# A change to a kernel

A Trainium2 kernel in raw Bass. Each change is traced through the code before it is run; then its result is given, and at the end why.

## The inputs

From the reference program:

~~~python
kernel_name = 'mk_macaron_d1_jaxref_r8_867f2d'
_drawn_inputs = setup_inputs
def setup_inputs(seed: int=0):
    np.random.seed(seed)
    _w = jnp.asarray
    def _L0_attn_setup():
        import jax, jax.numpy as jnp
        import numpy as np
        B, L, D = (2, 256, 128)
        H, HD = (16, 64)
        LD = 32
        key = jax.random.key(seed)
        ks = jax.random.split(key, 6)
        s = lambda fan_in: 1.0 / np.sqrt(fan_in)
        x_bld = jax.random.normal(ks[0], (B, L, D), dtype=jnp.float32)
        Wq = jax.random.normal(ks[1], (D, H, HD), dtype=jnp.float32) * s(D)
        Wkv_down = jax.random.normal(ks[2], (D, LD), dtype=jnp.float32) * s(D)
        Wk_up = jax.random.normal(ks[3], (LD, H, HD), dtype=jnp.float32) * s(LD)
        Wv_up = jax.random.normal(ks[4], (LD, H, HD), dtype=jnp.float32) * s(LD)
        Wout = jax.random.normal(ks[5], (H, HD, D), dtype=jnp.float32) * s(H * HD)
        return {'x_bld': x_bld, 'Wq': Wq, 'Wkv_down': Wkv_down, 'Wk_up': Wk_up, 'Wv_up': Wv_up, 'Wout': Wout}
    _L0_attn_in = _L0_attn_setup()
    def _L0_ffn_setup():
        import jax, jax.numpy as jnp
        import numpy as np
        INT4_QMAX = 7.0
        def simulate_quantize_int4(w):
            scale = jnp.max(jnp.abs(w)) / INT4_QMAX
            q = jnp.clip(jnp.round(w / scale), -8.0, 7.0)
            return q * scale
        key = jax.random.key(seed)
        k_x, k_w, k_bias, k_a, k_b = jax.random.split(key, 5)
        d_in, features, rank = (128, 128, 16)
        x = jax.random.normal(k_x, (4, 1024, d_in), dtype=jnp.float32)
        kernel = jax.random.normal(k_w, (d_in, features), dtype=jnp.float32)
        bias = jax.random.normal(k_bias, (features,), dtype=jnp.float32)
        a = jax.random.normal(k_a, (d_in, rank), dtype=jnp.float32) * (1.0 / np.sqrt(d_in))
        b = jax.random.normal(k_b, (rank, features), dtype=jnp.float32) * 0.01
        return {'x': x, 'kernel': kernel, 'bias': bias, 'a': a, 'b': b}
    _L0_ffn_in = _L0_ffn_setup()
    _d = {'L0_attn_x_bld': _L0_attn_in['x_bld'], 'L0_attn_Wq': _L0_attn_in['Wq'], 'L0_attn_Wkv_down': _L0_attn_in['Wkv_down'], 'L0_attn_Wk_up': _L0_attn_in['Wk_up'], 'L0_attn_Wv_up': _L0_attn_in['Wv_up'], 'L0_attn_Wout': _L0_attn_in['Wout'], 'L0_ffn_kernel': _L0_ffn_in['kernel'], 'L0_ffn_bias': _L0_ffn_in['bias'], 'L0_ffn_a': _L0_ffn_in['a'], 'L0_ffn_b': _L0_ffn_in['b']}
    _x0 = _d['L0_attn_x_bld']
    _d['L0_attn_x_bld'] = jax.random.normal(jax.random.fold_in(jax.random.key(seed), 1), (16, 512, 128), dtype=_x0.dtype)
    del _x0
    return _d
def setup_inputs(seed=0):
    import zlib
    import numpy as np
    out = dict(_drawn_inputs(seed))
    spreads = {}
    factors = {'L0_ffn_a': 8.0, 'L0_ffn_b': 8.0}
    for name, (base, spread) in spreads.items():
        noise = np.random.default_rng([zlib.crc32(name.encode()), seed]).standard_normal(out[name].shape)
        drawn = base * np.exp(spread * noise) if base else spread * noise
        out[name] = jnp.asarray(drawn.astype(out[name].dtype))
    for name, factor in factors.items():
        out[name] = (out[name] * factor).astype(out[name].dtype)
    return out
~~~

## The kernel

This version passes the check below. Parts that the changes do not touch are left out, as marked.

~~~python
from contextlib import ExitStack
import concourse.bass as bass
from concourse import mybir
F32 = mybir.dt.float32
F32R = mybir.dt.float32r
ALU = mybir.AluOpType
ACT = mybir.ActivationFunctionType
AX = mybir.AxisListType
P = 128
B, L, D = 16, 512, 128
H, HD, LD = 16, 64, 32
RANK = 16
TT = L // P
HG = P // LD
G = H // HG
EPS = 1e-5
# ... lines 17 to 37 stand in the diff
           + [(1, u) for u in HALF_UNITS[A_DELAY:]] + [(1, None)])
A_UNITS = len(A_ORDER)
MAX_T = [A_ORDER.index((half, None)) for half in range(2)]
LAST_OF_HALF = [max(v for v, (of, u) in enumerate(A_ORDER) if of == half and u) for half in range(2)]
# ... lines 42 to 50 stand in the diff
def wait_batch(eng, sem, t, off, per, k):
    if isinstance(t, int):
        if t * per + off * per + k > 0:
            eng.wait_ge(sem, t * per + off * per + k)
    else:
# ... lines 56 to 75 stand in the diff
TAIL_AT = [7, 10, 12]
# ... lines 77 to 96 left out
def macaron_block(nc, x, wq, wkv_down, wk_up, wv_up, wout, ffn_w, ffn_bias, ffn_a, ffn_b, out):
    ctx = ExitStack()
    with ctx:
        def sb(name, shape, dt=F32):
            return ctx.enter_context(nc.sbuf_tensor(name, shape, dt))
        def sem(name):
# ... lines 103 to 112 stand in the diff
        b_in = sb("b_in", [RANK, D])
        half_bias = sb("half_bias", [P, D])
        identity = sb("identity", [P, P])
# ... lines 116 to 118 left out
        wq_t = sb("wq_t", [P, H // 2, D])
# ... lines 120 to 150 left out
        xn = sb("xn", [P, TT, D])
        xn_t = sb("xn_t", [P, L])
        x_high = sb("x_high", [P, L], F32R)
# ... lines 154 to 177 stand in the diff
            if t == B - 1 and u >= WIDE_FROM:
                return wide_scores[(u - WIDE_FROM) % len(wide_scores)]
            return (score0, score1)[u % 2]
# ... lines 181 to 203 left out
        qh_made = sem("qh_made")
# ... lines 205 to 207 left out
        q_stacked = [[sem(f"q_stacked{half}{pair}") for pair in range(2)] for half in range(2)]
        keys_landed = sem("keys_landed")
        lat_landed = sem("lat_landed")
        a_full = sem("a_full")
        a_free = sem("a_free")
        max_made = sem("max_made")
        mask_made = sem("mask_made")
        mask_kept = sem("mask_kept")
# ... lines 216 to 222 stand in the diff
        y_free = sem("y_free")
# ... lines 224 to 239 left out
        def wait_batch_alone(eng, sem, t, off, per, k):
            wait_batch(eng, sem, t, off, per, k)
            eng.sem_inc(waits_passed, 1)
        def probs_of(s):
            return later_probs[s % TT - 1] if s % TT else first_probs[s // TT % 2]
        def stages(t):
            known = isinstance(t, int)
            return [not known or 0 <= t + off < B for off in (0, 1, 2, -1)]
        def is_first(t):
            return isinstance(t, int) and t == -2
        def front_bank(t, u):
            own = (score0, score1, y_bank, den_bank)
            return own[u - 3] if is_first(t) and 3 <= u < 3 + G else aux
# ... lines 253 to 268 stand in the diff
            sp.dma_start(ffn_in[:], ffn_w).then_inc(ffn_loaded, DMA)
            sp.dma_start(x_in[:, 0], x_tiles[0]).then_inc(x_loaded[0], DMA)
            bias = ffn_bias.rearrange("(o f) -> o f", o=1).broadcast_to([P, D])
            sp.dma_start(half_bias[:], bias).then_inc(bias_loaded, DMA)
# ... lines 273 to 276 left out
            ):
                sp.dma_start(dst, src).then_inc(late_loaded, DMA)
            def one_round(t, par):
                attend, top, prep, end = stages(t)
# ... lines 281 to 288 stand in the diff
                if top:
                    wait_batch_alone(sp, f_free, t, 1, F_UNITS, 9)
                    wait_batch_alone(sp, pv_done, t, -1, STEPS, STEPS)
                    sp.dma_start(lat[1 - par][:], lat_staged[:]).then_inc(lat_landed, DMA)
                if end:
                    wait_batch_alone(sp, x1_saved[1 - par], t, -1, *nth(1 - par))
                    wait_batch_alone(sp, t_free, t, -2, T_UNITS, 1)
                    sp.dma_start(x1_back[:], out_tiles[t - 1]).then_inc(x1_loaded, DMA)
                if not isinstance(t, int) or t + 3 < B:
                    wait_batch_alone(sp, f_normed, t, 1, 2, 1)
                    wait_batch_alone(sp, xb_made, t, 1, 1, 1)
                    sp.dma_start(x_in[:, 1 - par], x_tiles[t + 3]).then_inc(x_loaded[1 - par], DMA)
# ... lines 301 to 322 left out
            sp.wait_ge(out_stored, DMA * B)
            for saved in x1_saved:
                sp.wait_ge(saved, DMA * B // 2)
        @block.gpsimd
        def _(pool):
            nc.gpsimd.memset(identity[:], 0.0).then_inc(const_made, 1)
# ... lines 329 to 331 left out
            pool.wait_ge(const_made, 4)
# ... lines 333 to 370 stand in the diff
                    nc.gpsimd.memset(group_ones[:, of, of::G * TT], 1.0).then_inc(ones_made, 1)
                pool.wait_ge(ones_made, G * TT)
            def one_round(t, par):
                attend, top, prep, end = stages(t)
                front_at = FIRST_FRONT_AT if t == -1 else FRONT_AT
                def scale_and_bias(moments, per, off, mv, var, rstd, shift, chain, links, done):
                    wait_batch_alone(pool, moments, t, off, per, per)
                    nc.gpsimd.tensor_scalar(var, mv[:, :, 1], EPS, None, ALU.add).then_inc(chain, 1)
                    nc.gpsimd.tensor_scalar(shift[:, 0], mv[:, :, 0], -1.0, None, ALU.mult).then_inc(chain, 1)
# ... lines 380 to 383 left out
                def first_rstd(off):
                    wait_batch_alone(pool, f_moments, t, off, 2, 1)
                    nc.gpsimd.tensor_scalar(f_var[:, 0], f_mv[:, 0, :, 1], EPS, None, ALU.add).then_inc(f_pool, 1)
                    nc.gpsimd.tensor_scalar(first_shift[:, 0], f_mv[:, 0, :, 0], -1.0, None, ALU.mult).then_inc(f_pool, 1)
# ... lines 388 to 390 left out
                    nc.gpsimd.tensor_tensor(first_shift[:, 1], first_shift[:, 0], f_rstd[:, 0], ALU.mult).then_inc(f_rstd_made, 1)
                def close_y(i):
# ... lines 393 to 395 left out
                    nc.gpsimd.tensor_tensor(y_norm[:, :, tile], y_sb[:, :, tile], y_norm[:, :, tile],
                                            ALU.mult).then_inc(y_normed, 1)
# ... lines 398 to 404 stand in the diff
                    total = first_probs[g % 2][:, heads, j * P:L]
                    nc.gpsimd.tensor_tensor(total, total, later_probs[j - 1][:, heads], ALU.add).then_inc(added, 1)
# ... lines 407 to 413 left out
                def scale_y(g):
# ... lines 415 to 417 left out
                    nc.gpsimd.tensor_tensor(y_norm[:, g, :], y_sb[:, g, :], y_norm[:, g, :], ALU.mult).then_inc(y_normed, 1)
                for s in range(STEPS):
# ... lines 420 to 423 left out
                    for g in range(G):
                        if attend and end and s == SCALE_AT[g]:
                            scale_y(g)
                    if end and not attend and s == SCALE_AT[0]:
# ... lines 428 to 439 stand in the diff
                                       f_pool, 6, f_rstd_made)
                    if end and s == TAIL_AT[0] + 1:
# ... lines 442 to 444 left out
                    if is_first(t) and s == 0:
                        pool.wait_ge(w_dve, 3)
                        pool.wait_ge(bias_loaded, DMA)
                        nc.gpsimd.tensor_scalar(half_bias[:], half_bias[:], 0.5, None, ALU.mult).then_inc(const_made, 1)
# ... lines 449 to 464 left out
        def _(act):
            for dst, src in ((a_in[:], ffn_a), (b_in[:], ffn_b)):
                act.dma_start(dst, src).then_inc(ffn_loaded, DMA)
            for dst, src in (
                (wq_in[:], wq.rearrange("d h k -> d (h k)")),
                (wk_in[:], wk_up.rearrange("c h k -> c (h k)")),
# ... lines 471 to 480 stand in the diff
            act.wait_ge(x_loaded[0], DMA)
# ... lines 482 to 484 left out
            last.then_inc(f_normed, 1)
# ... lines 486 to 507 stand in the diff
                    wait_batch(act, y_normed, t, off - 1, G, g + 1)
                    nc.scalar.activation(y_sb[:, g, :], y_bank[:], ACT.Copy).then_inc(y_free, 1)
# ... lines 510 to 533 left out
                for s in range(STEPS):
# ... lines 535 to 538 left out
                    if end and s - 1 == TAIL_AT[1]:
                        wait_batch(act, t_full, t, -1, T_UNITS, 2)
                        nc.scalar.activation(xn3_t[:], aux[:], ACT.Copy).then_inc(t_free, 1)
                    if prep and s - 1 in front_at:
                        u = front_at.index(s - 1)
                        wait_batch(act, f_full, t, 2, F_UNITS, u + 1)
                        if u == 0:
                            nc.scalar.activation(xn_t[:], front_bank(t, u)[:], ACT.Copy).then_inc(f_free, 1)
# ... lines 547 to 549 left out
                        elif u == 2:
                            nc.scalar.activation(x_high[:], front_bank(t, u)[:], ACT.Copy).then_inc(xh_made, 1)
# ... lines 552 to 560 stand in the diff
                            nc.scalar.activation(lat_staged[:].rearrange("p i c -> p (i c)"), front_bank(t, u)[:, 0:TT * LD],
                                                 ACT.Copy).then_inc(f_free, 1)
# ... lines 563 to 583 left out
        def _(pe):
# ... lines 585 to 597 left out
            def query_products():
                pe.wait_ge(w_dve, 4)
                for j in range(H // 2):
                    for odd in range(2):
                        rows = slice(odd * HD, (odd + 1) * HD)
# ... lines 603 to 605 left out
            def value_products():
# ... lines 607 to 612 left out
                for j in range(H // 2):
                    for odd, o_bank in enumerate((y_bank, den_bank)):
                        rows = slice(odd * HD, (odd + 1) * HD)
                        e, g = (2 * j + odd) % HG, (2 * j + odd) // HG
                        last = nc.tensor.matmul(o_bank[e * LD:(e + 1) * LD, g * D:(g + 1) * D], wv_t[rows, j, :],
                                                wout_in[rows, j, :], start=True, stop=True)
                last.then_inc(w_pe, 1)
# ... lines 620 to 632 stand in the diff
                            pe.wait_ge(a_free, B * A_UNITS)
# ... lines 634 to 645 stand in the diff
                        wait_batch(pe, y_free, t, off, G, g)
                    for e in range(HG):
# ... lines 648 to 650 left out
                def weigh_ones(off, s):
# ... lines 652 to 657 left out
                        stay_busy_by_columns(BUSY[0])
# ... lines 659 to 665 stand in the diff
                                                    probs_of(s)[:, e, (i - j) * P:(i - j + 1) * P],
                                                    start=(g == 0 and j == DEN_PARTS[0] and i == j),
                                                    stop=(g == G - 1 and j == DEN_PARTS[-1] and i == TT - 1))
                    last.then_inc(den_done, 1)
                def max_unit(v):
                    half, unit = A_ORDER[v]
                    off, bank = 1, ring[v % RING]
                    if v == MAX_T[1]:
                        off = 0
# ... lines 675 to 705 stand in the diff
                    bank = front_bank(t, u)
# ... lines 707 to 710 left out
                    if is_first(t) and u == 4 + G:
                        pe.wait_ge(late_loaded, 5 * DMA)
# ... lines 713 to 743 left out
                def tail_waits(u):
# ... lines 745 to 748 left out
                    elif u == 0:
                        pe.wait_ge(f_free, F_UNITS * B)
# ... lines 751 to 763 stand in the diff
                        if attend:
# ... lines 765 to 849 left out
        def _(dve):
# ... lines 851 to 899 left out
            def keep_values():
# ... lines 901 to 903 left out
                for odd, o_bank in enumerate((y_bank, den_bank)):
                    for e in (odd, odd + 2):
                        rows = slice(e * LD, (e + 1) * LD)
                        last = nc.vector.tensor_copy(w_out[rows].rearrange("p g o -> p (g o)"), o_bank[rows, :])
                last.then_inc(w_dve, 1)
            def one_round(t, par):
                attend, top, prep, end = stages(t)
# ... lines 911 to 915 left out
                def moments(stats, mv, chain, per, k, off, done):
                    wait_batch_alone(dve, chain, t, off, per, k)
                    for i in range(TT):
                        last = nc.vector.bn_aggr(mv[:, i, :], stats[:, i, :])
                    last.then_inc(done, 1)
                def max_unit(v):
                    half, unit = A_ORDER[v]
                    off, bank = 1, ring[v % RING]
                    if v == MAX_T[1]:
                        off = 0
# ... lines 926 to 954 stand in the diff
                            nc.vector.tensor_tensor(total, total, later_probs[j - 1][:, heads], ALU.add).then_inc(added, 1)
                def next_statistics():
                    wait_batch(dve, x_loaded[1 - par], t, 3, *nth(1 - par))
# ... lines 958 to 995 left out
                for s in range(STEPS):
# ... lines 997 to 1033 left out
                        statistics(x2, t_stats, t_dve)
                        moments(t_stats, t_mv, t_dve, 1, 1, -1, t_moments)
# ... lines 1036 to 1042 stand in the diff
                        low = keys_staged[LD:2 * LD, :]
                        nc.vector.tensor_tensor(low, front_bank(t, 3 + G)[LD:2 * LD, :], low.bitcast(F32),
# ... lines 1045 to 1086 left out
~~~

## The check

Each version is built for the chip and then run in the instruction-level simulator with its race detector on. The run must end, and the outputs must be finite and agree with the reference within bounds. A version can fail by a data race, a semaphore race, a deadlock, NaN or inf, wrong values, a read of memory that it has not written, or a refusal by the build. The simulator fills memory that was never written with NaN and refuses most reads of bytes that still belong to an earlier tile.

## Change 1, to the kernel above

~~~diff
--- before.py
+++ after.py
@@ -17,21 +17,33 @@
 QMAX = 7.0
 ROUND = 1.5 * 2.0 ** 23
 KS = 3 * LD
-QUINT = 5
-MASK_ROWS = -(-P // QUINT)
-STEP_BITS = 26
+TRIO = 3
+HALF_TILE = P // 2
+SUB = L // HALF_TILE
+MASK_ROWS = -(-HALF_TILE // TRIO)
+STEP_BITS = 52
+CLEAR_BITS = 20
 KC = KS + MASK_ROWS
 KM = KC + 1
-KEY_BLOCKS = 8
-MASK_STEPS = 2 * QUINT + 8 + 2 * TT
-DIAG_BLOCK = [5, 6, 0, 4]
-PLAIN_BLOCK = [1, 2, 3, 7]
+REGION = 8
+STRIPS = REGION * (TT - 1) + 2 * TT + 2
+HIDDEN = [(REGION + 2) * j + 3 for j in range(TT)]
+SEEN = [slice(REGION * j + 2 * (1 - half), (REGION + 2) * j + 3 - half) for j in range(TT) for half in range(2)]
+OWN = [slice((REGION + 2) * j + 2, (REGION + 2) * j + 4) if half == 0 else slice(REGION * j, REGION * j + 2)
+       for j in range(TT) for half in range(2)]
+LATER = [slice(REGION * (TT - 1) + 2 * j + 2, REGION * (TT - 1) + 2 * j + 4) for j in range(TT - 1)]
+PLACES = [(0, REGION, 0, 2, 2, TT), (2, REGION + 2, 0, 2, 1, TT), (REGION + 2, REGION, 0, 0, 2, TT - 1),
+          (2 * REGION + 4, REGION, 2, 0, 2, TT - 2), (3 * REGION + 6, REGION, 4, 0, 2, TT - 3)]
+MASK_CHAIN = TRIO + 2 + 2 + TRIO + 1 + 2 + 1
+MASK_STEPS = MASK_CHAIN + 2 * 4
 F_UNITS = 9
 HALF = H // 2
 RING = 3
-MAX_TILES = HALF * TT
-HALF_UNITS = ([unit for h in (0, 4, 2, 6) for unit in (
-    [(h, 3)], [(h, 2), (h, 0)], [(h + 1, 3)], [(h + 1, 2), (h + 1, 0)], [(h, 1), (h + 1, 1)])])
+PAIRS = HALF // 2
+MAX_ROWS = PAIRS * SUB
+HALF_UNITS = ([unit for p in (0, 2) for unit in (
+    [(p, 7)], [(p, 6), (p, 0)], [(p, 5), (p, 1)], [(p, 4), (p, 2)],
+    [(p + 1, 7)], [(p + 1, 6), (p + 1, 0)], [(p + 1, 5), (p + 1, 1)], [(p + 1, 4), (p + 1, 2)], [(p, 3), (p + 1, 3)])])
 PAIR_UNITS = len(HALF_UNITS) // 2
 A_DELAY = 4
 A_ORDER = ([(0, u) for u in HALF_UNITS] + [(1, u) for u in HALF_UNITS[:A_DELAY]] + [(0, None)]
@@ -42,9 +54,9 @@
 T_UNITS = 3
 EARLY_MASKS = 2
 STEPS = G * TT
-SHARED = [L // (L - P * j) for j in range(TT)]
-SHARED = [n - n % 2 if n > 1 else 1 for n in SHARED]
-GROUP_SCORES = sum(HG // n for n in SHARED)
+PARTS_OF = [[None, (0, 1), (1, 1), (2, 1), (3, 1)], [None, (0, 2), (2, 2)], [None, (0, 4)], [None]]
+PART_AT = [[0, 1, 2, 3, 3], [0, 1, 2], [0, 2], [0]]
+GROUP_SCORES = sum(len(parts) for parts in PARTS_OF)
 SCORES = G * GROUP_SCORES
 DMA = 16
 Q_DMAS = 3 * HG // 2
@@ -56,20 +68,21 @@
         eng.wait_ge(sem, t * per + (off * per + k))
 def nth(par):
     return DMA // 2, DMA - DMA // 2 * par
-A_AT = [[], [0], [0, 3, 4, 5], [2], [0, 1, 2, 2, 4], [0, 4], [1], [2, 5], [1, 1, 2], [0, 2, 4, 5], [0, 2, 3, 5], [], [0, 2, 2, 3], [3, 5], [0, 0, 2, 5], [0, 0, 0, 3]]
-assert sum(len(at) for at in A_AT) == A_UNITS - 1 and len(A_AT) == STEPS
-FIRST_A_AT = [[], [0], [0, 3, 4, 5], [2], [0, 1, 2, 2, 4], [0, 4], [1], [2, 5], [1, 1, 2], [0, 2, 4, 5], [0, 2, 3, 5], [], [0, 2, 2, 3], [3, 5], [0, 0, 2, 5], [0, 0, 0, 3]]
+A_AT = [[], [0], [0, 3, 4, 5], [2], [0, 1, 2, 4], [0, 4], [1], [2, 5], [1, 1, 2], [0, 2, 4, 5], [0, 2, 3, 5], [], [0, 2, 3], [3, 5], [0, 0, 5], [0, 0, 3]]
+FIRST_A_AT = A_AT
 assert [sum(len(at) for at in table) for table in (A_AT, FIRST_A_AT)] == [A_UNITS - 1] * 2
-assert len(FIRST_A_AT) == STEPS
+assert len(A_AT) == len(FIRST_A_AT) == STEPS
 def units_at(t):
     return FIRST_A_AT if t == -1 else A_AT
 def units_of(t, s):
     table = units_at(t)
     first = sum(len(at) for at in table[:s])
     return list(range(first, first + len(table[s])))
-def score_unit(s, e):
+def score_unit(s, k):
     g, j = divmod(s, TT)
-    return g * GROUP_SCORES + sum(HG // n for n in SHARED[:j]) + e // SHARED[j]
+    return g * GROUP_SCORES + sum(len(parts) for parts in PARTS_OF[:j]) + k
+def scores_by(s):
+    return score_unit(s, len(PARTS_OF[s % TT]) - 1) + 1
 FRONT_AT = [0, 1, 4, 5, 8, 9, 11, 13, 14]
 FIRST_FRONT_AT = [0, 1, 4, 5, 8, 9, 11, 13, 14]
 MASK_AT = [1, 4, 7, 10]
@@ -103,10 +116,12 @@
             return ctx.enter_context(nc.semaphore(name))
         x_tiles = x.rearrange("b (i p) d -> b p i d", p=P)
         out_tiles = out.rearrange("b (i p) d -> b p i d", p=P)
-        wq_in = sb("wq_in", [P, H * HD])
-        wk_in = sb("wk_in", [LD, H * HD])
-        wv_in = sb("wv_in", [LD, H * HD])
-        wout_in = sb("wout_in", [P, H // 2, D])
+        y_sb = sb("y_sb", [P, G, L])
+        y_norm = sb("y_norm", [P, G, L])
+        wq_in = y_norm[:, 0:2].rearrange("p g l -> p (g l)")
+        wout_in = y_norm[:, 2:4].rearrange("p g (e o) -> p (g e) o", o=D)
+        wk_in = y_sb[0:LD, 0:2].rearrange("p g l -> p (g l)")
+        wv_in = y_sb[0:LD, 2:4].rearrange("p g l -> p (g l)")
         wkv3 = sb("wkv3", [P, 3, LD])
         ffn_in = sb("ffn_in", [P, D])
         a_in = sb("a_in", [P, RANK])
@@ -154,24 +169,22 @@
         x_low = sb("x_low", [P, L], F32R)
         xn3 = sb("xn3", [P, TT, D])
         xn3_t = sb("xn3_t", [P, L])
-        q_high = sb("q_high", [P, G, L], F32R)
-        q_low = sb("q_low", [P, G, L], F32R)
+        q_high = sb("q_high", [P, G // 2, SUB, 2, HALF_TILE], F32R)
+        q_low = sb("q_low", [P, G // 2, SUB, 2, HALF_TILE], F32R)
         lat_staged = sb("lat_staged", [P, TT, LD])
         keys_staged = sb("keys_staged", [KS, L], F32R)
-        q_stack = [sb(f"q_stack{i}", [KM, H, L], F32R) for i in range(2)]
-        keys = [sb(f"keys{i}", [KM, KEY_BLOCKS, P], F32R) for i in range(2)]
+        q_stack = [sb(f"q_stack{i}", [KM, H // 2, SUB, 2, HALF_TILE], F32R) for i in range(2)]
+        keys = [sb(f"keys{i}", [KM, STRIPS, HALF_TILE], F32R) for i in range(2)]
         lat = [sb(f"lat{i}", [P, TT, LD]) for i in range(2)]
-        maxima = sb("maxima", [P, H * TT])
-        block_max = sb("block_max", [P, H, TT])
-        max_t = [sb(f"max_t{i}", [HALF * TT, P], F32R) for i in range(2)]
+        maxima = sb("maxima", [P, 2, PAIRS, SUB])
+        strip_max = sb("strip_max", [P, 2, 3, PAIRS, SUB])
+        max_t = [sb(f"max_t{i}", [MAX_ROWS, P], F32R) for i in range(2)]
         first_probs = [sb(f"first_probs{i}", [P, HG, L]) for i in range(2)]
         later_probs = [sb(f"later_probs{j}", [P, HG, L - P * j]) for j in range(1, TT)]
         den_inv = sb("den_inv", [P, P])
-        y_sb = sb("y_sb", [P, G, L])
-        y_norm = sb("y_norm", [P, G, L])
         banks = [ctx.enter_context(nc.psum_tensor(f"bank{i}", [P, L], F32)) for i in range(8)]
-        mask_q = first_probs[0][KS:KC, 0, 0:P]
-        mask_k = first_probs[1][KS:KC, 0, 0:P]
+        mask_q = first_probs[0][KS:KC, 0, 0:HALF_TILE]
+        mask_k = first_probs[1][KS:KC, 0, 0:HALF_TILE]
         ring, (aux, score0, score1, y_bank, den_bank) = banks[:RING], banks[RING:]
         wide_scores = [*ring, score1, score0]
         def score_bank(t, u):
@@ -216,7 +229,6 @@
         max_landed = [sem("max_landed0"), sem("max_landed1")]
         s_full = sem("s_full")
         exp_done = sem("exp_done")
-        p_ready = sem("p_ready")
         pv_done = sem("pv_done")
         added = sem("added")
         den_done = sem("den_done")
@@ -253,16 +265,21 @@
         def rounds(eng, one_round):
             for t in range(-2, B + 1):
                 one_round(t, t % 2)
+        def strips(par, rows, of):
+            return keys[par][0:rows, of, :].rearrange("r s k -> r (s k)")
+        def every(strip_tile, first, step, at_once, count):
+            at = strip_tile[:, first:first + at_once, :]
+            return bass.AP(at.tensor, at.offset, [at.ap[0], [step * HALF_TILE, count], [1, at_once * HALF_TILE]])
         def stack_head(eng, par, half, e):
-            g0 = 2 * half
             for part, src in enumerate((q_high, q_high, q_low)):
-                dst = q_stack[par][part * LD:(part + 1) * LD, g0 * HG:(g0 + 2) * HG, :]
-                dst = dst.rearrange("c (g e) l -> c g e l", e=HG)[:, :, e, :]
-                eng.dma_start(dst.bitcast(F32), src[e * LD:(e + 1) * LD, g0:g0 + 2, :].bitcast(F32)).then_inc(q_stacked[half][e // 2], DMA)
+                dst = q_stack[par][part * LD:(part + 1) * LD, half * PAIRS + e].rearrange("c w o q -> c (w o q)")
+                eng.dma_start(dst.bitcast(F32), src[e * LD:(e + 1) * LD, half].rearrange("c w o q -> c (w o q)").bitcast(F32)
+                              ).then_inc(q_stacked[half][e // 2], DMA)
         def place_keys(eng, par):
-            staged = keys_staged[:].rearrange("c (b k) -> c b k", k=P).bitcast(F32)
-            for to, of in ((slice(1, 5), slice(0, 4)), (slice(5, 7), slice(0, 2)), (slice(0, 8, 7), slice(2, 4))):
-                eng.dma_start(keys[par][0:KS, to, :].bitcast(F32), staged[:, of, :]).then_inc(keys_landed, DMA)
+            staged = keys_staged[:].rearrange("c (b k) -> c b k", k=HALF_TILE).bitcast(F32)
+            for to, step, of, of_step, at_once, count in PLACES:
+                eng.dma_start(every(keys[par][0:KS].bitcast(F32), to, step, at_once, count),
+                              every(staged, of, of_step, at_once, count)).then_inc(keys_landed, DMA)
         block = ctx.enter_context(nc.Block())
         @block.sync
         def _(sp):
@@ -281,8 +298,8 @@
                 front_at = FIRST_FRONT_AT if t == -1 else FRONT_AT
                 def place_max(half):
                     wait_batch_alone(sp, a_free, t, 1 - half, A_UNITS, MAX_T[half] + 1)
-                    dst = q_stack[(1 + half + par) % 2][KC:KM, half * HALF:(half + 1) * HALF, :]
-                    sp.dma_start(dst.rearrange("o h (i q) -> o (h i) q", q=P).bitcast(F32),
+                    dst = q_stack[(1 + half + par) % 2][KC:KM, half * PAIRS:(half + 1) * PAIRS]
+                    sp.dma_start(dst.rearrange("o p w e q -> o (p w) (e q)").bitcast(F32),
                                  max_t[half][:].bitcast(F32)).then_inc(max_landed[half], DMA)
                 if attend:
                     place_max(1)
@@ -333,38 +350,45 @@
             nc.gpsimd.affine_select(out=identity[:], in_=identity[:], compare_op=ALU.not_equal, fill=1.0, base=0,
                                     pattern=[[-1, P]], channel_multiplier=1).then_inc(const_made, 1)
             pool.wait_ge(const_made, 5)
-            for r in range(QUINT):
-                nc.gpsimd.memset(mask_q[:, r::QUINT], 2.0 ** (STEP_BITS * (2 - r))).then_inc(mask_made, 1)
-            pool.wait_ge(mask_made, QUINT)
+            for a in range(TRIO):
+                nc.gpsimd.memset(mask_q[:, a::TRIO], 2.0 ** (STEP_BITS * (1 - a))).then_inc(mask_made, 1)
+            pool.wait_ge(mask_made, TRIO)
             nc.gpsimd.affine_select(out=mask_q, in_=mask_q, compare_op=ALU.is_ge, fill=0.0, base=0,
-                                    pattern=[[1, P]], channel_multiplier=-QUINT).then_inc(mask_made, 1)
-            pool.wait_ge(mask_made, QUINT + 1)
-            nc.gpsimd.affine_select(out=mask_q, in_=mask_q, compare_op=ALU.is_ge, fill=0.0, base=QUINT - 1,
-                                    pattern=[[-1, P]], channel_multiplier=QUINT).then_inc(mask_made, 1)
-            pool.wait_ge(mask_made, QUINT + 2)
+                                    pattern=[[1, HALF_TILE]], channel_multiplier=-TRIO).then_inc(mask_made, 1)
+            pool.wait_ge(mask_made, TRIO + 1)
+            nc.gpsimd.affine_select(out=mask_q, in_=mask_q, compare_op=ALU.is_ge, fill=0.0, base=TRIO - 1,
+                                    pattern=[[-1, HALF_TILE]], channel_multiplier=TRIO).then_inc(mask_made, 1)
+            pool.wait_ge(mask_made, TRIO + 2)
             def mask_keys():
-                base = QUINT + 2
+                base = TRIO + 2
                 pool.wait_ge(xb_made, 1)
                 for i in range(2):
                     nc.gpsimd.memset(keys[i][KS:KM].bitcast(F32), 1.0).then_inc(mask_made, 1)
-                for r in range(QUINT):
-                    nc.gpsimd.memset(mask_k[:, r::QUINT], -2.0 ** (STEP_BITS * (r - 2) - 6)).then_inc(mask_made, 1)
-                pool.wait_ge(mask_made, base + 2 + QUINT)
-                nc.gpsimd.affine_select(out=mask_k, in_=mask_k, compare_op=ALU.is_ge, fill=-2.0 ** 74, base=QUINT - 1,
-                                        pattern=[[-1, P]], channel_multiplier=QUINT).then_inc(mask_made, 1)
-                pool.wait_ge(mask_made, base + 3 + QUINT)
+                for a in range(TRIO):
+                    nc.gpsimd.memset(mask_k[:, a::TRIO],
+                                     -2.0 ** (STEP_BITS * (a - 2) + CLEAR_BITS)).then_inc(mask_made, 1)
+                pool.wait_ge(mask_made, base + 2 + TRIO)
+                nc.gpsimd.affine_select(out=mask_k, in_=mask_k, compare_op=ALU.is_ge, fill=-2.0 ** (STEP_BITS + CLEAR_BITS),
+                                        base=TRIO - 1, pattern=[[-1, HALF_TILE]],
+                                        channel_multiplier=TRIO).then_inc(mask_made, 1)
+                pool.wait_ge(mask_made, base + 3 + TRIO)
             def place_masks():
-                base = QUINT + 2
+                base = TRIO + 2
                 pool.wait_ge(f_rstd_made, 2)
                 for i in range(2):
                     nc.gpsimd.memset(keys[i][KS:KC].bitcast(F32), 0.0).then_inc(mask_made, 1)
-                pool.wait_ge(mask_made, base + 5 + QUINT)
+                pool.wait_ge(mask_made, base + 5 + TRIO)
                 nc.gpsimd.affine_select(out=mask_k, in_=mask_k, compare_op=ALU.is_ge, fill=0.0, base=0,
-                                        pattern=[[1, P]], channel_multiplier=-QUINT).then_inc(mask_made, 1)
-                pool.wait_ge(mask_made, base + 6 + QUINT)
+                                        pattern=[[1, HALF_TILE]], channel_multiplier=-TRIO).then_inc(mask_made, 1)
+                pool.wait_ge(mask_made, MASK_CHAIN)
                 for i in range(2):
-                    for block in DIAG_BLOCK:
-                        nc.gpsimd.tensor_copy(keys[i][KS:KC, block, :], mask_k).then_inc(mask_made, 1)
+                    nc.gpsimd.memset(every(keys[i][0:KS], HIDDEN[0], REGION + 2, 1, TT).bitcast(F32), 0.0).then_inc(mask_made, 1)
+                    nc.gpsimd.memset(every(keys[i][KS:KC], HIDDEN[0], REGION + 2, 1, TT).bitcast(F32),
+                                     -2.0 ** (STEP_BITS + CLEAR_BITS)).then_inc(mask_made, 1)
+                    for first, step in ((1, REGION), (2, REGION + 2)):
+                        nc.gpsimd.tensor_copy(every(keys[i][KS:KC], first, step, 1, TT),
+                                              mask_k[:, None, :].broadcast_to([MASK_ROWS, TT, HALF_TILE])
+                                              ).then_inc(mask_made, 1)
                 pool.wait_ge(mask_made, MASK_STEPS)
             def select_rows():
                 for of in range(G * TT):
@@ -398,7 +422,7 @@
                 def add_probs(off, g, j, part):
                     turn = PARTS * (g * len(ADDED) + ADDED.index(j)) + part
                     wait_batch(pool, pv_done, t, off, STEPS, g * TT + 1)
-                    wait_batch(pool, p_ready, t, off, STEPS, g * TT + j + 1)
+                    wait_batch(pool, exp_done, t, off, SCORES, scores_by(g * TT + j))
                     if j != ADDED[0]:
                         wait_batch(pool, added, t, off, PARTS * G * len(ADDED), turn - PARTS + 1)
                     heads = slice(part * HG // PARTS, (part + 1) * HG // PARTS)
@@ -428,12 +452,6 @@
                         close_y(0)
                         close_y(2)
                     adds(s, 0)
-                    if attend:
-                        n = min(P, L)
-                        wait_batch_alone(pool, exp_done, t, 0, SCORES, score_unit(s, HG - 1) + 1)
-                        diag = probs_of(s)[:, :, 0:n]
-                        nc.gpsimd.affine_select(out=diag, in_=diag, compare_op=ALU.is_ge, fill=0.0, base=0,
-                                                pattern=[[0, HG], [1, n]], channel_multiplier=-1).then_inc(p_ready, 1)
                     if prep and s == front_at[1] + 1:
                         wait_batch(pool, f_normed, t, 1, 2, 2)
                         scale_and_bias(f_moments, 2, 2, f_mv[:, 1], f_var[:, 1], f_rstd[:, 1], f_shift,
@@ -471,10 +489,10 @@
             ):
                 act.dma_start(dst, src).then_inc(w_loaded, DMA)
             def mask_queries(i, g):
-                heads = q_stack[i][KS:KC, g * HG:(g + 1) * HG, :].rearrange("r h (i q) -> r (h i) q", q=P)
-                nc.scalar.activation(heads, mask_q[:, None, :].broadcast_to([MASK_ROWS, HG * TT, P]),
+                heads = q_stack[i][KS:KC, 2 * g:2 * (g + 1)].rearrange("r p w e q -> r (p w e) q")
+                nc.scalar.activation(heads, mask_q[:, None, :].broadcast_to([MASK_ROWS, HG * SUB, HALF_TILE]),
                                      ACT.Copy).then_inc(mask_kept, 1)
-            act.wait_ge(mask_made, QUINT + 2)
+            act.wait_ge(mask_made, TRIO + 2)
             for g in range(EARLY_MASKS):
                 mask_queries(0, g)
             act.wait_ge(f_rstd_made, 1)
@@ -486,22 +504,27 @@
             def one_round(t, par):
                 attend, top, prep, end = stages(t)
                 front_at = FIRST_FRONT_AT if t == -1 else FRONT_AT
-                def exp(s, e):
-                    n, heads = L - P * (s % TT), SHARED[s % TT]
-                    if e % heads:
-                        return
-                    u = score_unit(s, e)
+                def exp(s, at):
+                    g, j = divmod(s, TT)
+                    for k, part in enumerate(PARTS_OF[j]):
+                        if PART_AT[j][k] == at:
+                            exp_part(s, g, j, k, part)
+                def exp_part(s, g, j, k, part):
+                    n, u = L - P * j, score_unit(s, k)
                     wait_batch(act, s_full, t, 0, SCORES, u + 1)
-                    g, j = divmod(s, TT)
-                    if e == 0:
+                    if k == 0:
                         wait_batch(act, pv_done, t, 0, STEPS, s - TT + 1)
                         if j in ADDED:
                             wait_batch(act, added, t, 0, PARTS * G * len(ADDED),
                                        PARTS * ((g - 1) * len(ADDED) + ADDED.index(j) + 1))
                         else:
                             wait_batch(act, den_done, t, 0, 2 * G, 2 * g - 1 if j else 2 * g - 2)
-                    nc.scalar.activation(probs_of(s)[:, e:e + heads, 0:n],
-                                         score_bank(t, u)[:, 0:heads * n].rearrange("p (e q) -> p e q", e=heads),
+                    if part is None:
+                        out, heads, cols = probs_of(s)[:, :, 0:P], HG, P
+                    else:
+                        (e, heads), cols = part, n - P
+                        out = probs_of(s)[:, e:e + heads, P:n]
+                    nc.scalar.activation(out, score_bank(t, u)[:, 0:heads * cols].rearrange("p (e q) -> p e q", e=heads),
                                          ACT.Exp).then_inc(exp_done, 1)
                 def read_y(off, g):
                     wait_batch(act, pv_done, t, off, STEPS, TT * (g + 1))
@@ -552,9 +575,12 @@
                         elif 3 <= u < 3 + G:
                             for stacked in q_stacked[(u - 3) // 2]:
                                 wait_batch(act, stacked, t, 2, Q_DMAS * DMA, 0)
-                            nc.scalar.activation(q_high[:, u - 3, :], front_bank(t, u)[:], ACT.Copy).then_inc(qh_made, 1)
+                            g = u - 3
+                            nc.scalar.activation(q_high[:, g // 2, :, g % 2, :],
+                                                 front_bank(t, u)[:].rearrange("p (w q) -> p w q", q=HALF_TILE),
+                                                 ACT.Copy).then_inc(qh_made, 1)
                         elif u == 3 + G:
-                            wait_batch(act, keys_landed, t, 2, DMA, 0)
+                            wait_batch(act, keys_landed, t, 2, len(PLACES) * DMA, 0)
                             nc.scalar.activation(keys_staged[:], front_bank(t, u)[0:KS, :], ACT.Copy).then_inc(kh_made, 1)
                         elif u == 4 + G:
                             wait_batch(act, lat_landed, t, 2, DMA, 0)
@@ -620,13 +646,15 @@
             def one_round(t, par):
                 attend, top, prep, end = stages(t)
                 front_at = FIRST_FRONT_AT if t == -1 else FRONT_AT
-                def score(s, e):
+                def score(s, at):
                     g, j = divmod(s, TT)
-                    n, heads = L - P * j, SHARED[j]
-                    if e % heads:
-                        return
-                    u = score_unit(s, e)
-                    if e == 0 and j == 0 and g % 2 == 0:
+                    for k, part in enumerate(PARTS_OF[j]):
+                        if PART_AT[j][k] == at:
+                            score_part(s, g, j, k, part)
+                def score_part(s, g, j, k, part):
+                    n, u = L - P * j, score_unit(s, k)
+                    bank = score_bank(t, u)
+                    if k == 0 and j == 0 and g % 2 == 0:
                         wait_batch(pe, max_landed[g // 2], t, 0, DMA, DMA)
                     if t == B - 1 and u >= WIDE_FROM:
                         if u == WIDE_FROM:
@@ -634,12 +662,22 @@
                         wait_batch(pe, exp_done, t, 0, SCORES, u - len(wide_scores) + 1)
                     else:
                         wait_batch(pe, exp_done, t, 0, SCORES, u - 1)
-                    first = g * HG + e
-                    nc.tensor.matmul(score_bank(t, u)[:, 0:heads * n], keys[par][:, PLAIN_BLOCK[j], :],
-                                     q_stack[par][:, first:first + heads, j * P:L], start=True, stop=True).then_inc(s_full, 1)
+                    pair, of = g // 2 * PAIRS, g % 2
+                    if part is None:
+                        for half in range(2):
+                            w = 2 * j + half
+                            out = bank[:].rearrange("p (e q) -> p e q", e=HG)[:, :, half * HALF_TILE:(half + 1) * HALF_TILE]
+                            last = nc.tensor.matmul(out, strips(par, KM, OWN[w]), q_stack[par][:, pair:pair + HG, w, of, :],
+                                                    start=True, stop=True)
+                    else:
+                        e, heads = part
+                        last = nc.tensor.matmul(bank[:, 0:heads * (n - P)], strips(par, KM, LATER[j]),
+                                                q_stack[par][:, pair + e:pair + e + heads, 2 * (j + 1):SUB, of, :],
+                                                start=True, stop=True)
+                    last.then_inc(s_full, 1)
                 def weigh_latents(off, s):
                     g, j = divmod(s, TT)
-                    wait_batch(pe, p_ready, t, off, STEPS, s + 1)
+                    wait_batch(pe, exp_done, t, off, SCORES, scores_by(s))
                     if s == 0:
                         wait_batch(pe, lat_landed, t, off, DMA, DMA)
                     if j == 0:
@@ -659,7 +697,7 @@
                     if j == 0:
                         wait_batch(pe, added, t, off, PARTS * G * len(ADDED), PARTS * (g + 1) * len(ADDED))
                     else:
-                        wait_batch(pe, p_ready, t, off, STEPS, s + 1)
+                        wait_batch(pe, exp_done, t, off, SCORES, scores_by(s))
                     for i in range(j, TT):
                         for e in range(HG):
                             last = nc.tensor.matmul(den_bank[e * LD:(e + 1) * LD, 0:P], group_ones[:, g * TT + i, :],
@@ -675,31 +713,24 @@
                     wait_batch(pe, a_free, t, off, A_UNITS, v - RING + 1)
                     if unit is None:
                         wait_batch(pe, max_made, t, off, 2, half + 1)
-                        nc.tensor.transpose(bank[0:MAX_TILES, 0:P], maxima[:, half * MAX_TILES:(half + 1) * MAX_TILES],
+                        nc.tensor.transpose(bank[0:MAX_ROWS, 0:P], maxima[:, half].rearrange("q p w -> q (p w)"),
                                             identity[:]).then_inc(a_full, 1)
                         return
                     if unit in (HALF_UNITS[0], HALF_UNITS[PAIR_UNITS]):
                         wait_batch(pe, q_stacked[half][HALF_UNITS.index(unit) // PAIR_UNITS], t, 1, Q_DMAS * DMA, Q_DMAS * DMA)
                     if v == 0:
-                        wait_batch(pe, keys_landed, t, 1, 3 * DMA, 3 * DMA)
+                        wait_batch(pe, keys_landed, t, 1, len(PLACES) * DMA, len(PLACES) * DMA)
                         if isinstance(t, int) and t == -1:
                             pe.wait_ge(mask_kept, G)
-                            pe.wait_ge(mask_made, 2 * QUINT + 8 + TT)
+                            pe.wait_ge(mask_made, MASK_STEPS)
                         if t == 0:
                             pe.wait_ge(mask_kept, 2 * G)
                     col = 0
-                    for h, j in unit:
-                        if j == 0:
-                            blocks = slice(DIAG_BLOCK[0], DIAG_BLOCK[0] + 1)
-                        elif j == 1:
-                            blocks = slice(PLAIN_BLOCK[0], DIAG_BLOCK[1] + 1, DIAG_BLOCK[1] - PLAIN_BLOCK[0])
-                        elif j == 2:
-                            blocks = slice(DIAG_BLOCK[2], PLAIN_BLOCK[1] + 1)
-                        else:
-                            blocks = slice(PLAIN_BLOCK[0], DIAG_BLOCK[3] + 1)
-                        n = P * (j + 1)
-                        last = nc.tensor.matmul(bank[:, col:col + n], q_stack[1 - par][0:KC, half * HALF + h, j * P:(j + 1) * P],
-                                                keys[1 - par][0:KC, blocks, :], start=True, stop=True)
+                    for p, w in unit:
+                        n = HALF_TILE * (w + 1)
+                        queries = q_stack[1 - par][0:KC, half * PAIRS + p, w].rearrange("r e q -> r (e q)")
+                        last = nc.tensor.matmul(bank[:, col:col + n], queries, strips(1 - par, KC, SEEN[w]),
+                                                start=True, stop=True)
                         col += n
                     last.then_inc(a_full, 1)
                 def front_unit(u):
@@ -751,13 +782,13 @@
                 def stay_busy(n):
                     pe.wait_ge(exp_done, B * SCORES)
                     for _ in range(n):
-                        nc.tensor.matmul(score1[:, 0:L // 2], identity[:], wq_in[:, 0:L // 2], start=True, stop=True)
+                        nc.tensor.matmul(score1[:, 0:L // 2], identity[:], wq_t[:, 0:2, :], start=True, stop=True)
                 def stay_busy_by_columns(n):
                     pe.wait_ge(exp_done, B * SCORES)
                     for i in range(n):
                         for e in range(HG):
                             nc.tensor.matmul(score1[e * LD:(e + 1) * LD, 0:L], identity[:, e * LD:(e + 1) * LD],
-                                             wq_in[:, 0:L], start=True, stop=True)
+                                             wq_t[:, 0:4, :], start=True, stop=True)
                 def project_out(i):
                     if i == 0:
                         tail_waits(0)
@@ -926,29 +957,32 @@
                     wait_batch(dve, a_full, t, off, A_UNITS, v + 1)
                     if unit is None:
                         wait_batch(dve, max_landed[half], t, 1 - half, DMA, 0)
-                        nc.vector.tensor_scalar(max_t[half][:], bank[0:MAX_TILES, 0:P], -1.0, None, ALU.mult).then_inc(a_free, 1)
+                        nc.vector.tensor_scalar(max_t[half][:], bank[0:MAX_ROWS, 0:P], -1.0, None, ALU.mult).then_inc(a_free, 1)
                         return
-                    h, j = half * HALF + unit[0][0], unit[0][1]
-                    if j == 3:
-                        out, seg = maxima[:, h * TT + j:h * TT + j + 1], bank[:]
-                    elif j == 2:
-                        out, seg = block_max[:, h, :], bank[:].rearrange("q (b k) -> q b k", k=P)
+                    p, w = unit[0]
+                    if w == 7:
+                        out, strip = maxima[:, half, p, w:w + 1], L
+                    elif w == 3:
+                        out, strip = maxima[:, half, p:p + 2, w], (w + 1) * HALF_TILE
                     else:
-                        out, seg = maxima[:, h * TT + j:(h + 2) * TT:TT], bank[:].rearrange("q (e k) -> q e k", e=2)
-                    nc.vector.tensor_reduce(out, seg, AX.X, ALU.max).then_inc(a_free, 1)
+                        strip = P if w == 5 else HALF_TILE
+                        out = strip_max[:, half, 6 - w, p, 0:L // strip]
+                    nc.vector.tensor_reduce(out, bank[:].rearrange("q (b k) -> q b k", k=strip), AX.X,
+                                            ALU.max).then_inc(a_free, 1)
                     if v == LAST_OF_HALF[half]:
-                        heads = slice(half * HALF, (half + 1) * HALF)
-                        rows = maxima[:].rearrange("q (h j) -> q h j", j=TT)
                         wait_batch(dve, a_free, t, 1, A_UNITS, v + 1)
-                        nc.vector.tensor_reduce(rows[:, heads, 2], block_max[:, heads, 0:3], AX.X, ALU.max)
-                        nc.vector.tensor_copy(rows[:, heads, 0], block_max[:, heads, 3]).then_inc(max_made, 1)
+                        for of, first, end in ((0, 0, 7), (1, 0, 3), (2, 0, 5), (2, 5, 8)):
+                            w = (6, 5, 4)[of] if first == 0 else 2
+                            nc.vector.tensor_reduce(maxima[:, half, :, w], strip_max[:, half, of, :, first:end], AX.X, ALU.max)
+                        nc.vector.tensor_copy(maxima[:, half, :, 0], strip_max[:, half, 0, :, 7])
+                        nc.vector.tensor_copy(maxima[:, half, :, 1], strip_max[:, half, 1, :, 3]).then_inc(max_made, 1)
                 def last_adds(s):
                     for j, part, step in LAST_ADD_AT:
                         if (s - step) % TT == 0 and t + (0 if s >= step else -1) == B - 1:
                             off, g = (0, (s - step) // TT) if s >= step else (-1, (s - step + STEPS) // TT)
                             turn = PARTS * (g * len(ADDED) + ADDED.index(j)) + part
                             wait_batch(dve, pv_done, t, off, STEPS, g * TT + 1)
-                            wait_batch(dve, p_ready, t, off, STEPS, g * TT + j + 1)
+                            wait_batch(dve, exp_done, t, off, SCORES, scores_by(g * TT + j))
                             wait_batch(dve, added, t, off, PARTS * G * len(ADDED), turn - PARTS + 1)
                             heads = slice(part * HG // PARTS, (part + 1) * HG // PARTS)
                             total = first_probs[g % 2][:, heads, j * P:L]
@@ -1036,7 +1070,9 @@
                     if prep and s - 1 in front_at[3:3 + G]:
                         g = front_at.index(s - 1) - 3
                         wait_batch(dve, qh_made, t, 2, G, g + 1)
-                        nc.vector.tensor_tensor(q_low[:, g, :], front_bank(t, 3 + g)[:], q_high[:, g, :].bitcast(F32),
+                        nc.vector.tensor_tensor(q_low[:, g // 2, :, g % 2, :],
+                                                front_bank(t, 3 + g)[:].rearrange("p (w q) -> p w q", q=HALF_TILE),
+                                                q_high[:, g // 2, :, g % 2, :].bitcast(F32),
                                                 ALU.subtract).then_inc(f_free, 1)
                     if prep and s == front_at[3 + G] + 1:
                         wait_batch(dve, kh_made, t, 2, 1, 1)
~~~

### Trace

1. The diff in order.
- Constants: mask in trios of 64 (MASK_ROWS 22, KC 118, KM 119), STRIPS 34, strip tables, PLACES, MAX_ROWS 32, HALF_UNITS rebuilt, hence A_ORDER and A_UNITS.
- PARTS_OF/PART_AT replace SHARED; A_AT is shorter; `scores_by` is new.
- `wq_in`, `wout_in`, `wk_in`, `wv_in` become views of `y_norm` and `y_sb`.
- q_high, q_low, q_stack, keys, maxima, strip_max get new shapes; `p_ready` goes.
- stack_head, place_keys, place_max, the mask chain and mask_queries are rewritten.
- The causal select on Pool goes; its waits move to `exp_done`.
- exp and score are split into parts; PE and DVE max_unit are rewritten over `ring`; stay_busy reads wq_t; q_low indexing changes.

2. Key strips. PLACES writes 0,1/8,9/16,17/24,25 from blocks 0..7; 2,12,22,32 from 0,2,4,6; 10,11/18,19/26,27 from 0,1; 20,21/28,29 from 2,3; 30,31 from 4,5. SEEN for j=1 gives 10..12 (k0,k1,k2) and 8..11 (k2,k3,k0,k1); for j=3, 26..32 and 24..31. OWN gives (2,3),(0,1) up to (32,33),(24,25). LATER gives 26,28,30. Strips 4-7, 14 and 15 get no key, and no slice reads them. Every strip read has a writer: PLACES or the HIDDEN memset at 3,13,23,33.

3. Mask values. Query q=3r+a holds 2^(52(1-a)) in row r only. Own-trio keys hold -2^(52(a'-2)+20), so the product is -2^(52(a'-a-1)+20): at most 2^-32 in magnitude for a'<=a, 2^20 or 2^72 beyond. Later keys give 2^20, 2^72 or 2^124, below fp32's limit. The diagonal copies sit at 1,9,17,25 and 2,12,22,32; LATER's 26..31 stay at zero. Hidden strips have -2^72 in every row. Row 118 keeps 1.0 for the negated maximum. The causal select is thus replaced by exponentials of hugely negative numbers, finite.

4. Mask counts. 3+1+1=5; `mask_keys` 2+3 gives 10 and waits 10, select 11, waits 11; `place_masks` 13 and waits 13, select 14 = MASK_CHAIN, then 8 more = 22 = MASK_STEPS. PE waits 22 before v=0 at t=-1, covering both key buffers.

5. Weight views. wq_in is 2*512 = 1024 columns; wout_in 2*4 = 8 blocks; wk_in and wv_in 1024 on 32 partitions. Could y writes clobber them? The printed copy into `y_sb` is in read_y, behind `pv_done`; PE increments it after its one-time products, and the Trainium skill (TensorE) states that matmuls start and complete in program order. First y_norm writers are partly in left-out lines. Space: -16384 B of weights, +9216 B of keys, +512 B of strip_max; it shrinks.

6. Score parts. j=0: 4x128, then four of 384; j=1: 512, then two of 2x256; j=2: 512 and 4x128; j=3: 512. Counts 5+3+2+1 = 11 per group, SCORES 44 as before. The None part runs two `start=True` matmuls into one bank at disjoint columns. The PSUM page says the flag clears bits and not data, and neither matmul accumulates afterwards, so both halves survive. `exp_part` reads e by q in that order and writes 0:P or P:n of probs. Weighing waits `scores_by(s)`, the last part's count.

7. keys_landed. PE waits 80 per batch, the total of five DMAs; Act waits (t+2)*80 before restaging. Both name full totals.

8. Max units. Widths 512, 448+64, 384+128, 320+192, 256+256 fill one bank. DVE takes strips 64 (w=6, 4), 128 (w=5), 256 (w=3), 512. The closing reduces take 0:7, 0:3, 0:5, 5:8 and copies index 7 and 3: w=6,5,4,2,0,1 with the direct 7 and 3, all eight. The transposed rows (p w) by (e q) match place_max's destination. VectorE is FIFO, and `max_made` is on its last copy.

9. Unit numbering. HALF_UNITS is 18, so A_ORDER is 18+4+1+14+1 = 38, MAX_T = [22, 37], LAST_OF_HALF = [17, 36]. A_AT sums 0+1+4+1+4+2+1+2+3+4+4+0+3+2+3+3 = 37 = A_UNITS-1, so the assert holds. Previously HALF_UNITS was 20 and A_ORDER 42.

10. Does bank rotation survive 38? Both engines use `ring[v % RING]` with v restarting per batch, and PE waits `wait_batch(pe, a_free, t, off, A_UNITS, v - RING + 1)`. That wait assumes that the bank's previous user was three units ago. 42 is a multiple of 3; 38 leaves 2. At a batch's end v=35 uses ring[2], v=36 ring[0], v=37 ring[1]. The next v=0 uses ring[0], last used by v=36; its wait is base-2, proving only through v=35. The next v=1 uses ring[1], last used by v=37; its wait is base-1, proving only through v=36. v=2 waits for base, which is enough.

11. Can other waits close these? For v=0: v=37's transpose on PE waits `max_made` half+1 = 2, made after DVE's `wait_batch(dve, a_free, t, 1, A_UNITS, v + 1)` with v=36. If v=37 comes first on PE (`off = 0` places it in the following round, where A_AT[0] is empty), v=36 has been read. This one closes.

12. For v=1 with round t=0: v=37 is the 38th unit of batch 0; DVE reads `bank[0:MAX_ROWS, 0:P]` of ring[1] with tensor_scalar and makes a_free 38. PE reaches v=1 of batch 1 at s=2 (A_AT[1] holds v=0, A_AT[2] begins with v=1), with a wait of 0*38+38+1-3+1 = 37. That is met by v=36. The unit writes (p=0, w=6) over ring[1] columns 0:448 in all partitions, including what DVE reads. Which printed PE wait between the two needs a_free 38 or its DMA? `max_landed[1]` would, through place_max(1), but PE asks for it only at g=2, s=8. Scores at s=0..2 wait for Act's `exp_done` and for max_landed[0]; v=0 waits for a_free 36, the q_stacked and keys_landed of a batch prepared earlier. None names DVE's read of v=37. Left-out front and den lines could order it by chance; the printed ones do not.

13. The PSUM page says any TensorE write against a VectorE read in the same bank and quadrant must be semaphore-guarded. In time, DVE probably reads v=37 well before s=2, so values may come out right, yet the pair stays unordered, and it recurs in each round with both `attend` and `top`.

14. Remaining places. q_low, q_high and stack_head have matching [.., w, of, q] orders; stay_busy reads wq_t 256 and 512 columns, as wide as its outputs. No fault there.

15. Weighing: masks, strips, counts and aliases hold on the printed lines. The rotation of three banks over 38 units leaves PE's v=1 write of ring[1] unordered with DVE's read of the half-1 maxima of the batch before. The forecast is a data race on that PSUM bank, with the doubt that an unprinted wait orders it.

Verdict before the run: it fails with a data race (chance of passing: 35 in 100).

### Result

The version failed with a data race.

~~~text
PsumBankConflict: PSUM bank conflict (core 0): PE WRITE(bank1) and the earlier DVE READ(bank1) both use PSUM bank 1, partitions 0-31, and nothing orders them: the earlier instruction is DVE instruction #131 and engine PE is only synchronized with DVE instructions through #130.
Prior Instruction I-13366 : DVE TensorScalarPtr wait:S[a_full]>=38 out=[dt.float32r@max_t1_set:[[128, 32], [1, 128]]] in=[dt.float32@bank1_set:[[512, 32], [1, 128]], -1] op0=AluOpType.mult reverse0=False op1=AluOpType.bypass reverse1=False apply_transpose=False is_tensor_scalar_addr=False is_scalar_tensor_tensor=False is_tensor_tensor_scan=False negate_second_output=False  update:S[a_free]++1
Current Instruction I-5805 :  PE Matmult wait:S[a_free]>=37 out=[dt.float32@bank1_set:[[512, 128], [1, 448]]] in=[dt.float32r@keys1_set+1664:[[2176, 118], [1, 448]], dt.float32r@q_stack1_set+768:[[8192, 118], [1, 128]]] start_tensor_calc=True stop_tensor_calc=True tile_size=(128, 128) tile_position=(0, 0) 
~~~

## Trying a fix

Steps 10 to 12 found this. `PE Matmult` with `a_free>=37`, 448 columns in bank1, is v=1 of batch 1; `DVE TensorScalarPtr` with `a_full>=38` reads v=37 of batch 0. The first units must wait for the tail that `A_UNITS % RING` leaves: v=0 for 37, v=1 for 38.

~~~diff
--- before.py
+++ after.py
@@ -711,5 +711,6 @@
                     if v == MAX_T[1]:
                         off = 0
-                    wait_batch(pe, a_free, t, off, A_UNITS, v - RING + 1)
+                    freed = v - RING + 1 if v >= RING else min(v - A_UNITS % RING + 1, 0)
+                    wait_batch(pe, a_free, t, off, A_UNITS, freed)
                     if unit is None:
                         wait_batch(pe, max_made, t, off, 2, half + 1)
~~~

The offsets for v=0, 1, 2 become -1, 0, 0, so each names the last reader of its ring bank; later units keep theirs. v=2 already waited for the full previous batch in the same step, so a new deadlock is unlikely. The first batch still waits for nothing, and no space changes. The main risk is a second fault hidden until now, such as the weight views under left-out writers of `y_norm` or a wait in a later round. Chance of passing: 82 in 100.

The patched version passed the check.

The run confirms that the new wait orders the pair, though the patched version was not run on a chip; no run tested the `v=0` offset alone. It cures the fault and gives up the overlap of `v=1` with that read. "each names the last reader of its ring bank" is false for `v=2`, which waits for the whole previous batch (a count of 38 in batch 1), while `ring[2]` was last read by `v=35`, at a count of 36. "The first batch still waits for nothing" holds only below `RING`.

## Why change 1 failed

A wait that counts units across batches with the offset `v - RING + 1` protects a bank only when its previous user lies at least `RING` units back. The rule follows from `ring[v % RING]` against the per-batch count in `wait_batch`. Before the change `A_UNITS` was a multiple of `RING`, which protected these lines. The PSUM page says such a collision raises `PSUM_COLLISION` and corrupts reads, so on a chip the maxima can come back wrong if the two overlap.

The trace in hindsight. Steps 9, 10 and 12 decided it and hold. Recounted and agreeing: the mask chain of 14 and 22, PLACES 5 times 16, 37 entries in `A_AT`, 11 scores per group, and the net space saving.

Step 12 left open whether an unprinted wait orders the pair; the failing run settles that none does. Step 11 took it that v=37 precedes v=0 on PE, which rests on left-out lines, as does part of step 5's order between the one-time products and the writers of y. The trace named no second fault, and the patched version showed none.

To carry over. When a change alters the number of units per batch over a ring of PSUM banks, check that the count is still a multiple of the ring size, that the waits of a batch's first units allow for the remainder, that the bank index runs across batches as the semaphore wait does, or that another wait orders the new write after the bank's last read.
